# A change to a kernel

A Trainium2 kernel in raw Bass. Each change is traced through the code before it is run; then its result is given, and at the end why.

## The inputs

The reference program's inputs, by name, type and shape:

~~~text
x: float32 [64, 64, 256]
cond_1024: float32 [64, 256]
L0_cond_weight: float32 [512, 512]
L0_cond_bias: float32 [512]
L1_cond_gate_w: float32 [768, 4]
L1_cond_gate_b: float32 [4]
L1_cond_time_w: float32 [256, 8]
L1_cond_time_b: float32 [8]
L1_cond_ew1: float32 [4, 256, 1024]
L1_cond_eb1: float32 [4, 1024]
L1_cond_ew2: float32 [4, 1024, 256]
L1_cond_eb2: float32 [4, 256]
L1_cond_sw1: float32 [256, 1024]
L1_cond_sb1: float32 [1024]
L1_cond_sw2: float32 [1024, 256]
L1_cond_sb2: float32 [256]
~~~

## The kernel

This version passes the check below. Parts that the changes do not touch are left out, as marked.

~~~python
from contextlib import ExitStack
import concourse.bass as bass
from concourse import mybir
F32 = mybir.dt.float32
F32R = mybir.dt.float32r
BF16 = mybir.dt.bfloat16
I32 = mybir.dt.int32
ALU = mybir.AluOpType
ACT = mybir.ActivationFunctionType
AX_X = mybir.AxisListType.X
P = 128
B = 64
T = 64
D = 256
K = D // P
E = 4
HID = 1024
NCH = HID // P
GT = 8
NG = T // GT
NS = NG + 1
QT = 4
SLOTS = 8
WIDE = 12
LAST = 10
HEAD = T // 3
PROP = T - 2 * HEAD
EARLY = [0, 5, 10]
IN_RANGE = "a slot holds the number of the one batch that took it, or 0 or 1"
PHASES = [(0, 0, LAST), (1, 0, 6), (1, 6, LAST)]
LOW_LAG = 3
MAXG = (2 * B + (SLOTS - 1) * E + 3) // SLOTS
NSLOT = MAXG * WIDE
PIECE = 512
KEEP = 448
WCOLS = K * HID
RING = 3
ORDER = [E, 0, 3, 1, 2]
RUNS = [(0, 1, T, T), (0, 2, 2 * HEAD, PROP), (HEAD, 1, T, T - HEAD), (0, 1, T, T)]
TOKS = [n * length for _, n, _, length in RUNS]
MASKED_EXPERT, MASKED_STEP = 1, HEAD
PROP_AT = 2 * HEAD
assert PROP == HEAD + 1
RUN_OF = [0, 0, 3, 1, 2]
WEIGHTS_OF = [1, 1, 2, 3, 4]
LOADS = [2, None, 3, 4, None]
NQ = len(RUN_OF)
END = NQ - 1
SHORT = 5
SPLIT, SPLIT_E = 3, 2
assert RUN_OF[SPLIT] == ORDER[SPLIT_E + 1] == MASKED_EXPERT
PER = [SLOTS, SHORT, SLOTS, WIDE, LAST]
PAIR = 2 * WIDE - 1
COLS = [TOKS[e] * p - (PROP if q == SPLIT else 0) for q, (e, p) in enumerate(zip(RUN_OF, PER))]
MANY = 4096
LESS = SLOTS - SHORT
FEWEST = 3
NC, NJ = 7, 8
def over(values, n):
    return [v for v in values if v < B] + [MANY] * (n - sum(v < B for v in values))
GROUP_AT = [over([SLOTS * j - LESS * a for j in range(FEWEST + a // 3, B)], NC) for a in (1, 2, 3)]
# ... lines 62 to 64 left out
NCNT = len(GROUP_AT)
FIRST_RUN = [[-1, 1, 1, 0, 0, 0, FEWEST + 1 - LESS], [1, 0, 0, 0, 0, 0, FEWEST], [1, 0, 0, 1, 0, 0, FEWEST + 1],
             [1, 0, 0, 1, 1, 0, FEWEST + 2], [1, 0, 0, 1, 1, 1, FEWEST + 3]]
START_OF = [[0] * (NCNT + 1), *FIRST_RUN[1:4], FIRST_RUN[0], FIRST_RUN[4]]
COL_OF = [0, 4, 1, 2, 3, 5]
JUMP_AT = [[SLOTS * j for j in range(1, NJ + 1)], over([SLOTS * j for j in range(1, B)], NJ),
           over([PAIR * j for j in range(1, B)], NJ), over([LAST * j for j in range(1, B)], NJ)]
JUMP = [WIDE - SLOTS, WIDE - SLOTS, 1, WIDE - LAST]
CUT_AT = [j * PAIR + WIDE - 1 for j in range(3)]
assert CUT_AT[-1] + PAIR >= B and COLS[SPLIT] <= 512
POS_AT, LIST_AT = 2, 5
C_FIRST = [2, 3, 0, 1]
FIRST_PIECES = [0, 2, 4, 1, 3, 5, 6, 7]
PIECE_AT = {3: [0], 4: [1], 5: [2, 3], 6: [4], 7: [5], GT: [6], GT + 1: [7]}
PUT_OFF = [[], [], [], [0, 1], [2, 3], [4, 5], [6, 7], [8, 9], [10, 11], [12, 13], [14, 15], [16, 17],
           [18, 20], [19, 21], [22], [23]]
X_PARTS = [[0, 1], [2], [3], []]
X_HIGH_AT = {1: [GT, GT + 1], 2: [GT + 2, GT + 3]}
DVE_LOW = {6: 2, 7: 5, 8: SLOTS}
BOUNDS_AT = {9: (1, 2), 10: (3, 4), 11: (5,)}
C_TRI = 0
C_IOTA = C_TRI + B
C_BIDX = C_IOTA + NSLOT
C_EIGHTS = C_BIDX + 1
C_TIE = C_EIGHTS + NCNT * NC
C_CUM = C_TIE + E * E
C_JUMP = C_CUM + (NQ + 1) * (NCNT + 1)
C_BY = C_JUMP + E * NJ
C_CUT = C_BY + E
C_MASK = C_CUT + len(CUT_AT)
C_END = C_MASK + WIDE + 1
S_B1, S_B2, S_GW, S_TW, S_GB, S_TB, S_B0 = 0, 40, 50, 74, 90, 94, 102
S_END = 106
def cond_resid_kernel(nc, x, w0, w_exp, small, consts, out):
    ctx = ExitStack()
    with ctx:
        def sb(name, shape, dt=F32):
            return ctx.enter_context(nc.sbuf_tensor(name, shape, dt))
        def psum(name, shape):
            return ctx.enter_context(nc.psum_tensor(name, shape, F32))
        def sem(name):
            return ctx.enter_context(nc.semaphore(name))
# ... lines 107 to 113 left out
        wh = y_all[:].bitcast(BF16).rearrange("p (i k n) -> p i k n", i=3, k=K)
        y_w = y_all[:, 0:1024].rearrange("p (k n) -> p k n", k=K)
        agg = y_all[:, 640:640 + 3 * K * B].rearrange("p (i k b) -> p i k b", i=3, k=K)
        pick = y_all[0:B, 0:NSLOT]
        pick_w = y_all[0:B, NSLOT:2 * NSLOT]
        raw_w0 = acc[:, 0, 32:64, :].rearrange("p t b -> p (t b)").rearrange("p (k n) -> p k n", n=2 * D)
        stage = sb("stage", [P, RING, PIECE])
        g_f = sb("g_f", [P, 2, 512])
        g_hi = sb("g_hi", [P, 2, 512], F32R)
        g_lo = sb("g_lo", [P, 2, 512], F32R)
        uc = sb("uc", [P, 2, K, B])
        d_t = sb("d_t", [P, K, B])
        first = sb("first", [P, S_END + 2 * K * B])
        par = first[:, 0:S_END]
        h_f = first[:, S_END:S_END + 2 * K * B].rearrange("p (i k b) -> p i k b", i=2, k=K)
        h_r = sb("h_r", [P, K, B])
        h_b = sb("h_b", [P, 3, K, B], BF16)
        seg = sb("seg", [P, 3, K, B])
        con = sb("con", [P, C_END])
        turn = sb("turn", [P, 2])
        gs = sb("gs", [P, 96])
        w_col, w_bias = gs[:, 0:LAST], gs[:, LAST:2 * LAST]
        bias_z = gs[:, 82:82 + 2 * K]
        silu = con[:, 0:K * B]
        rest = g_f
        cmp_c = h_r[:, 0, 0:NCNT * NC].rearrange("p (e s) -> p e s", s=NC)
        cmp_j = h_r[0:B, 0, 0:E * NJ].rearrange("p (e s) -> p e s", s=NJ)
        ones_f = d_t[:].rearrange("p k b -> p (k b)")
        cum = h_r[:, 1, 0:(NQ + 1) * (NCNT + 1)].rearrange("p (q e) -> p q e", q=NQ + 1)
        slot_w = uc[:].rearrange("p i k b -> p (i k b)")[:, 0:NSLOT]
        slot_b = h_f[0:1].rearrange("p i k b -> p (i k b)")[:, 0:WIDE + NSLOT].bitcast(I32)
        starts = gs[:, 30:30 + NQ + 1].bitcast(I32)
        zy = psum("zy", [P, 3 * K, 512])
        zb = zy[:, 0:4].rearrange("p (i a) (m t b) -> p i a m t b", i=2, m=2, t=QT)
        hp = [psum(f"hp{i}", [P, 512]) for i in range(2)]
        yp = [zy[:, 4 + k] for k in range(K)]
        gp, lists = zy[:, 0], zy[:, 1]
        y_rest = zy[:, 0]
        y_last = [zy[:, 2 + k] for k in range(K)]
        mod_f = gs[0:B, 0:8]
        logit = gs[0:B, 8:12]
        nmax = gs[0:B, 12:13]
        ex = gs[0:B, 13:17]
        esum = gs[0:B, 17:18]
        score = gs[0:B, 18:22]
# ... lines 159 to 171 left out
        before = gs[0:B, 86:86 + E]
        cut = gs[0:B, 90:91]
# ... lines 174 to 187 left out
        c_done, tanh_c = sem("c_done"), sem("tanh_c")
        z_done, tanh_done, d_done, q_done, h_done = (sem(n) for n in ("z_done", "tanh_done", "d_done", "q_done", "h_done"))
        h1_done, hr_done, h2_done, h3_done = (sem(n) for n in ("h1_done", "hr_done", "h2_done", "h3_done"))
        x1_sum, x1_hi, x1a_hi, x1_done, seg_done = (sem(n) for n in ("x1_sum", "x1_hi", "x1a_hi", "x1_done", "seg_done"))
        l1_done, l2_done, part_done, y_read = sem("l1_done"), sem("l2_done"), sem("part_done"), sem("y_read")
        gelu_done, ghi_done, glo_done = sem("gelu_done"), sem("ghi_done"), sem("glo_done")
        silu_t, silu_done, mod_mm = sem("silu_t"), sem("silu_done"), sem("mod_mm")
        agg_done, gate_mm, nmax_done, exp_done = sem("agg_done"), sem("gate_mm"), sem("nmax_done"), sem("exp_done")
        sel_done, pos_mm, starts_done, pick_done, list_mm, batches_done = (
            sem(n) for n in ("sel_done", "pos_mm", "starts_done", "pick_done", "list_mm", "batches_done"))
        pick_w_done, weight_mm = sem("pick_w_done"), sem("weight_mm")
        dve_math = sem("dve_math")
        gather_done, yw_done, add_done = sem("gather_done"), sem("yw_done"), sem("add_done")
        head_ready, out_ready = sem("head_ready"), sem("out_ready")
        col_done, w_ready, yw_last = sem("col_done"), sem("w_ready"), sem("yw_last")
        NP = 2 * WCOLS // PIECE
        def w_of(i):
            return w_buf[i % 2]
        def kept(part, j, n):
            return w_of(E + 1)[:, part, j * KEEP:j * KEEP + n]
        def chunk_of(j, n, keep):
            if keep:
                return kept(0, j, n), kept(1, j, n)
            return g_hi[:, j % 2, 0:n], g_lo[:, j % 2, 0:n]
        def raw_of(j, n, keep):
            if keep and j % 4 >= 2:
                return stage[:, j % 2, 0:n]
            return g_f[:, j % 2, 0:n]
        def group_bounds(eng, which=range(1, NQ + 1)):
            eng.wait_ge(starts_done, 1)
            return [eng.value_load(starts[0:1, COL_OF[q]:COL_OF[q] + 1], min_val=0, max_val=MAXG) for q in which]
        def y_bank(r):
            return [zy[:, bass.ds(((r + 1) % 2) * K + 2 + k, 1), :].rearrange("p i n -> p (i n)") for k in range(K)]
        def steps_of(q):
            if isinstance(q, int) and q in (0, NS - 1):
                return slice(0, QT) if q == 0 else slice(T - QT, T)
            return bass.ds(q * GT - QT, GT)
        def width(q):
            return (QT if isinstance(q, int) and q in (0, NS - 1) else GT) * B
        def chunk_at(g, i):
            return (g - 1, i + QT) if i < QT else (g, i - QT)
        def first_chunks(i):
            return {QT + 1: [0, 1], QT + 2: [2], QT + 3: [3]}.get(i, [])
        def piece_at(n):
            c = FIRST_PIECES[n] if n < NP else n % NP
            return slice(c * PIECE, (c + 1) * PIECE)
        def pieces_at(j):
            return [[], [0], [1], [2], [3], [4], [5], [6, 7]][j]
        def tokens_of(t, e, b):
            first, n, step, length = RUNS[e]
            v = t[..., first:first + n * length, bass.ds(b, 1)]
            if len(v.shape) == 5:
                v = v.rearrange("p s k (i t) b -> p (s k) i (t b)", i=n)
            else:
                v = v.rearrange("p k (i t) b -> p k i (t b)", i=n)
            return bass.AP(v.tensor, v.offset, [list(v.ap[0]), list(v.ap[1]), [step * B, n], [B, length]])
        def half_of(t, par, b):
            v = t[..., bass.ds(par * PROP_AT, PROP), bass.ds(b, 1)]
            if len(v.shape) == 5:
                return v.rearrange("p s k t b -> p (s k) (t b)")
            return v.rearrange("p k t b -> p k (t b)")
        def slot_cols(q, s):
            n = TOKS[RUN_OF[q]]
            return slice(s * n, COLS[q] if s == PER[q] - 1 else (s + 1) * n)
        def masked_steps(t):
            v = t[:, :, MASKED_STEP:MASKED_STEP + 1]
            return bass.AP(v.tensor, v.offset, [list(v.ap[0]), list(v.ap[1]), [TOKS[MASKED_EXPERT], WIDE]])
        block = ctx.enter_context(nc.Block())
        @block.sync
        def _(sp):
            sp.dma_start(raw_w0[:, K:2 * K], w0[:, K * 2 * D:2 * K * 2 * D].rearrange("p (k n) -> p k n", k=K)).then_inc(s_wh, 16)
            sp.dma_start(acc[:, :, 0:QT], x[:, :, 0:QT]).then_inc(s_x0, 16)
            sp.dma_start(acc[:, :, QT:GT], x[:, :, QT:GT]).then_inc(s_x4, 16)
            sp.dma_start(acc[:, :, GT:T // 2], x[:, :, GT:T // 2]).then_inc(s_x1, 16)
            for n in range(len(ORDER) * NP):
                if n == RING:
                    sp.wait_ge(wx_split, K)
                    sp.wait_ge(wh_split, K)
                    sp.wait_ge(raw_read, 1)
                    sp.dma_start(acc[:, :, T // 2:T], x[:, :, T // 2:T]).then_inc(s_x2, 16)
                    sp.dma_start(con[:], consts).then_inc(s_con, 16)
                if n >= RING:
                    sp.wait_ge(piece_done, n - RING + 1)
                sp.dma_start(stage[:, n % RING], w_exp[ORDER[n // NP], :, piece_at(n)]).then_inc(piece_in[n % RING], 16)
            sp.wait_ge(head_ready, 1)
            sp.dma_start(out[:, :, 0:HEAD], acc[:, :, 0:HEAD]).then_inc(s_out, 16)
            for k in range(K):
                sp.wait_ge(out_ready, k + 1)
                sp.dma_start(out[:, k, HEAD:T], acc[:, k, HEAD:T]).then_inc(s_out, 16)
            sp.wait_ge(s_out, 16 * (1 + K))
        @block.gpsimd
        def _(pool):
            def x_low(s):
                pool.tensor_tensor(x_hl[:, 1, :, bass.ds(s, 1), :], acc[:, :, bass.ds(s, 1), :],
                                   x_hl[:, 0, :, bass.ds(s, 1), :].bitcast(F32), ALU.subtract).then_inc(xs_done, 1)
            def split_x(s, own):
                pool.tensor_copy(x_hl[:, 0, :, bass.ds(s, 1), :], acc[:, :, bass.ds(s, 1), :]).then_inc(xs_hi, 1)
                pool.wait_ge(xs_hi, own)
                x_low(s)
            def add_h(s, i, late=False):
                a = acc[:, :, bass.ds(s, 1), :].rearrange("p k t b -> p k (t b)")
                hi = x_hl[:, 0, :, bass.ds(s, 1), :].rearrange("p k t b -> p k (t b)")
                lo = x_hl[:, 1, :, bass.ds(s, 1), :].rearrange("p k t b -> p k (t b)")
                pool.wait_ge(h3_done if late else h_done, s + 2)
                pool.tensor_tensor(hi, a, h_f[:, 1 - i % 2], ALU.add).then_inc(x1_hi, 1)
                pool.tensor_tensor(a, a, h_f[:, 1 - i % 2], ALU.add).then_inc(x1_sum, 1)
                pool.wait_ge(x1_sum, s + 1)
                pool.tensor_tensor(lo, a, hi.bitcast(F32), ALU.subtract).then_inc(x1_done, 1)
            def head_sum(s):
                a = acc[:, :, s, :]
                pool.wait_ge(h3_done, s + 2)
                pool.tensor_tensor(a, a, h_f[:, 1 - s % 2], ALU.add).then_inc(x1_sum, 1)
            def head_low(s):
                pool.wait_ge(x1a_hi, s + 1)
                pool.tensor_tensor(x_hl[:, 1, :, s, :], acc[:, :, s, :], x_hl[:, 0, :, s, :].bitcast(F32),
                                   ALU.subtract).then_inc(x1_done, 1)
            def add_seg(s, nth):
                a = acc[:, :, bass.ds(s, 1), :].rearrange("p k t b -> p k (t b)")
                sg = seg[:, bass.ds((s * 3 + 2) // 64, 1)].rearrange("p s k b -> p (s k) b")
                pool.wait_ge(seg_done, nth)
                pool.tensor_tensor(sg, sg, a, ALU.add).then_inc(seg_done, 1)
# ... lines 309 to 347 left out
            for c in range(T - QT, NS * NCH):
# ... lines 349 to 353 left out
                if c >= T - QT + 2:
                    pool.wait_ge(l2_done, c - 1)
                pool.wait_ge(ghi_done, c + 1)
                pool.tensor_tensor(g_lo[:, c % 2, 0:n], g_f[:, c % 2, 0:n], g_hi[:, c % 2, 0:n].bitcast(F32),
# ... lines 358 to 383 left out
        def first_z(a):
            return hp[a][:, 0:2 * K * B].rearrange("p (k t b) -> p k t b", k=K, t=2)
        def z_of(s, i, buf, a):
            if isinstance(s, int) and s < 2:
                return first_z(a)[:, :, s]
            return zb[:, buf, a, :, i % QT, :]
        @block.scalar
        def _(act):
            def seed(buf, done):
                act.activation(zy[:, 2 * buf:2 * buf + 2].rearrange("p a (m n) -> p (a m) n", m=K),
                               bias_z.unsqueeze(2).to_broadcast([P, 2 * K, QT * B]), ACT.Copy).then_inc(done, 1)
            def seed_next(a):
                act.activation(zb[:, 0, a, :, 2:QT].rearrange("p m t b -> p m (t b)"),
                               bias_z[:, a * K:(a + 1) * K].unsqueeze(2).to_broadcast([P, K, (QT - 2) * B]), ACT.Copy).then_inc(seeded_next, 1)
            def seed_half(buf, a, done):
                act.activation(zy[:, 2 * buf + a].rearrange("p (m n) -> p m n", m=K),
                               bias_z[:, a * K:(a + 1) * K].unsqueeze(2).to_broadcast([P, K, QT * B]), ACT.Copy).then_inc(done, 1)
            def tanh(s, i, buf):
                act.wait_ge(c_done, s + 1)
                act.activation(uc[:, 1], z_of(s, i, buf, 1), ACT.Tanh).then_inc(tanh_c, 1)
                act.wait_ge(z_done, s + 1)
                act.activation(uc[:, 0], z_of(s, i, buf, 0), ACT.Tanh, scale=0.5).then_inc(tanh_done, 1)
                if i % QT == QT - 1:
                    act.wait_ge(tanh_c, s + 1)
                    act.wait_ge(tanh_done, s + 1)
                    seed(buf, seeded)
            def gelu_chunk(g, j, e, n, very_first=False, keep=False):
                c = g * NCH + j
                act.wait_ge(l1_done, c + 1)
                if not very_first:
                    act.wait_ge(glo_done, c - 3 if keep and j >= 2 else c - 1)
                act.activation(raw_of(j, n, keep), hp[j % 2][:, 0:n], ACT.Gelu_apprx_tanh,
                               bias=par[:, S_B1 + e * NCH + j:S_B1 + e * NCH + j + 1]).then_inc(gelu_done, 1)
                act.wait_ge(gelu_done, c + 1)
                if keep:
                    act.wait_ge(l2_done, c - NCH + 1)
                elif not very_first:
                    act.wait_ge(l2_done, c - 1)
                act.activation(chunk_of(j, n, keep)[0], raw_of(j, n, keep), ACT.Copy).then_inc(ghi_done, 1)
            def x_high(t):
                act.activation(x_hl[:, 0, :, t, :], acc[:, :, t, :], ACT.Copy).then_inc(xa_hi, 1)
            def piece_high(n):
                act.wait_ge(piece_in[n % RING], 16 * (n // RING + 1))
                act.activation(w_of(n // NP)[:, 0, piece_at(n)], stage[:, n % RING], ACT.Copy).then_inc(piece_hi, 1)
            act.dma_start(first[:, 0:S_END + K * B], small).then_inc(s_first, 16)
            act.dma_start(raw_w0[:, 0:K], w0[:, 0:K * 2 * D].rearrange("p (k n) -> p k n", k=K)).then_inc(s_wx, 16)
            act.wait_ge(warm_ready, 1)
            act.activation(gs[:, 64:65], gs[:, 65:66], ACT.Gelu_apprx_tanh)
            act.wait_ge(s_first, 16)
            act.activation(uc[:, 0], h_f[:, 0], ACT.Tanh, scale=0.5).then_inc(silu_t, 1)
            act.wait_ge(opened, 1)
            act.activation(hp[1][:, 0:2 * K * B].rearrange("p (k n) -> p k n", k=K),
                           par[:, S_B0 + K:S_B0 + 2 * K].unsqueeze(2).to_broadcast([P, K, 2 * B]), ACT.Copy).then_inc(seeded_first, 1)
            act.wait_ge(s_wh, 16)
            for k in range(K):
                act.activation(wh[:, 0, k], raw_w0[:, K + k], ACT.Copy).then_inc(wh_first, 1)
            act.wait_ge(bias_ready, 1)
            act.wait_ge(opened, 2)
            seed_next(1)
            for k in range(K):
                act.wait_ge(wh_rest, k + 1)
                act.activation(wh[:, 1, k], rest[:, k], ACT.Copy).then_inc(wh_mid, 1)
            for i in range(GT):
                tanh(i, i, i // QT)
                if i == 0:
                    seed_next(0)
                    act.wait_ge(s_wx, 16)
                    for k in range(K):
                        act.activation(wx[:, 0, k], raw_w0[:, k], ACT.Copy).then_inc(wx_hi, 1)
                if i == 1:
                    act.wait_ge(s_x4, 16)
                    act.activation(x_hl[:, 0, :, QT:GT], acc[:, :, QT:GT], ACT.Copy).then_inc(x4_hi, 1)
                    act.wait_ge(opened, 3)
                    seed_half(1, 0, seeded_next)
# ... lines 458 to 462 left out
                if i:
                    act.wait_ge(x1_sum, i)
                    act.activation(x_hl[:, 0, :, i - 1, :], acc[:, :, i - 1, :], ACT.Copy).then_inc(x1a_hi, 1)
                for n in PIECE_AT.get(i, []):
                    piece_high(n)
# ... lines 468 to 489 left out
            for c in range(T - QT, NS * NCH):
                if c == T - QT + 1:
                    act.wait_ge(nmax_done, 1)
                    act.activation(ex, logit, ACT.Exp, bias=nmax).then_inc(exp_done, 1)
                gelu_chunk(c // NCH, c % NCH, E, width(c // NCH))
            sv = [0] + group_bounds(act)
            for q in range(NQ):
                e = RUN_OF[q]
                n = COLS[q]
                with act.Fori(sv[q], sv[q + 1]) as r:
                    if q < END and LOADS[q] is None:
                        for j in range(NCH):
                            gelu_chunk(r + NS, j, e, n)
                    elif q < END:
                        with act.If(sv[q] < r):
                            for j in range(NCH):
                                gelu_chunk(r + NS, j, e, n)
                        with act.Else():
                            for j in range(NCH):
                                gelu_chunk(r + NS, j, e, n)
                                if pieces_at(j) == [0]:
                                    act.wait_ge(l2_done, (r + NS) * NCH)
                                for m in pieces_at(j):
                                    piece_high(LOADS[q] * NP + m)
                    else:
                        for j in range(NCH):
                            if j == 2:
                                act.wait_ge(piece_done, len(ORDER) * NP)
                            gelu_chunk(r + NS, j, e, n, keep=True)
            n = TOKS[RUN_OF[END]]
            act.wait_ge(w_ready, 1)
            for i in range(1, len(PHASES)):
                k, a, b = PHASES[i]
                if i < len(PHASES) - 1:
                    act.wait_ge(part_done, (sv[NQ] + NS) * 2)
                else:
                    act.wait_ge(l2_done, (sv[NQ] + NS) * NCH)
                for s in range(a, b):
                    c = slice(s * n, (s + 1) * n)
                    bank = y_rest if i == 2 else zy[:, bass.ds((sv[NQ] % 2) * K + 2 + k, 1), :].rearrange("p i n -> p (i n)")
                    act.activation(y_w[:, k, c], bank[:, c], ACT.Identity, bias=w_bias[:, s:s + 1],
                                   scale=w_col[:, s:s + 1]).then_inc(yw_last, 1)
        @block.vector
        def _(dve):
            count = [0]
            def link(ins):
                count[0] += 1
                ins.then_inc(dve_math, 1)
                dve.wait_ge(dve_math, count[0])
            def split_lo(g, j, n, keep=False):
                c = g * NCH + j
                hi, lo = chunk_of(j, n, keep)
                dve.wait_ge(ghi_done, c + 1)
                dve.tensor_tensor(lo, raw_of(j, n, keep), hi.bitcast(F32), ALU.subtract).then_inc(glo_done, 1)
            def piece_low(n):
                w = w_of(n // NP)
                dve.wait_ge(piece_hi, n + 1)
                dve.tensor_tensor(w[:, 1, piece_at(n)], stage[:, n % RING], w[:, 0, piece_at(n)].bitcast(F32),
                                  ALU.subtract).then_inc(piece_done, 1)
            def split_state(s, h):
                dve.wait_ge(h1_done, s + 2)
                dve.wait_ge(h_done, s + 2)
                dve.tensor_tensor(h_b[:, 1], h, h_b[:, 0], ALU.subtract).then_inc(h2_done, 1)
                dve.tensor_tensor(h_r[:], h, h_b[:, 0], ALU.subtract).then_inc(hr_done, 1)
                dve.wait_ge(hr_done, s + 2)
                dve.wait_ge(h2_done, s + 2)
                dve.tensor_tensor(h_b[:, 2], h_r[:], h_b[:, 1], ALU.subtract).then_inc(h3_done, 1)
            def cell(s, i, first=False):
# ... lines 558 to 562 left out
                dve.scalar_tensor_tensor(out=d_t[:], in0=uc[:, 0], scalar=1.0, in1=d_t[:],
                                         op0=ALU.add, op1=ALU.mult).then_inc(q_done, 1)
                dve.wait_ge(q_done, s + 1)
                dve.scalar_tensor_tensor(out=h_b[:, 0], in0=d_t[:], scalar=0.5, in1=uc[:, 1],
                                         op0=ALU.mult, op1=ALU.add).then_inc(h1_done, 1)
                if not first:
                    dve.wait_ge(x1_sum, s - 1)
                dve.scalar_tensor_tensor(out=h_f[:, 1 - i % 2], in0=d_t[:], scalar=0.5, in1=uc[:, 1],
                                         op0=ALU.mult, op1=ALU.add).then_inc(h_done, 1)
                split_state(s, h_f[:, 1 - i % 2])
            def shared_out(g, y):
                dve.wait_ge(l2_done, (g + 1) * NCH)
                dve.wait_ge(x1_done, T if isinstance(g, int) and g == NS - 1 else g * GT + QT)
                for k in range(K):
                    a = acc[:, k, steps_of(g), :].rearrange("p t b -> p (t b)")
                    last = dve.scalar_tensor_tensor(out=a, in0=y[k][:, 0:width(g)], scalar=par[:, S_B2 + E * K + k:S_B2 + E * K + k + 1],
                                                    in1=a, op0=ALU.add, op1=ALU.add)
                last.then_inc(y_read, 1)
            dve.memset(gs[:, 65:66], 0.0).then_inc(warm_ready, 1)
            dve.wait_ge(s_first, 16)
            dve.tensor_scalar(bias_z[:, 0:K], par[:, S_B0:S_B0 + K], 1.0, None, ALU.add)
            dve.tensor_copy(bias_z[:, K:2 * K], par[:, S_B0 + K:S_B0 + 2 * K]).then_inc(bias_ready, 1)
            dve.wait_ge(opened, 1)
            dve.tensor_scalar(hp[0][:, 0:2 * K * B].rearrange("p (k n) -> p k n", k=K),
                              par[:, S_B0:S_B0 + K].unsqueeze(2).to_broadcast([P, K, 2 * B]), 1.0, None, ALU.add).then_inc(seeded_first, 1)
            for state in (h_done, h1_done, h2_done, hr_done, h3_done):
                dve.sem_inc(state, 1)
            dve.sem_inc(xs_done, QT)
            dve.wait_ge(silu_t, 1)
            link(dve.scalar_tensor_tensor(out=uc[:, 1], in0=uc[:, 0], scalar=1.0, in1=h_f[:, 0], op0=ALU.add, op1=ALU.mult))
            dve.tensor_scalar(silu, uc[:, 1], 0.5, None, ALU.mult).then_inc(silu_done, 1)
            for k in range(K):
                dve.wait_ge(wh_first, k + 1)
# ... lines 596 to 643 left out
            def gate_means():
                dve.wait_ge(seg_done, T + 1)
                dve.memset(ones_f, 1.0)
                link(dve.tensor_tensor(agg[:, 1], seg[:, 0], seg[:, 2], ALU.add))
                link(dve.tensor_tensor(agg[:, 0], agg[:, 1], seg[:, 1], ALU.add))
                link(dve.tensor_tensor(agg[:, 2], seg[:, 1], seg[:, 2], ALU.add))
                link(dve.tensor_scalar(agg[:, 0], agg[:, 0], 1.0 / T, None, ALU.mult))
                dve.tensor_scalar(agg[:, 1:3], agg[:, 1:3], 1.0 / (HEAD + PROP), None, ALU.mult).then_inc(agg_done, 1)
            def gate_logits():
                dve.wait_ge(gate_mm, 1)
                link(dve.tensor_tensor(logit, gp[0:B, 0:E], par[0:B, S_GB:S_GB + E], ALU.add))
                link(dve.scalar_tensor_tensor(out=logit, in0=mod_f[:, 0:E], scalar=1.0, in1=logit, op0=ALU.add, op1=ALU.mult))
                link(dve.tensor_tensor(logit, logit, mod_f[:, E:2 * E], ALU.add))
                link(dve.tensor_reduce(nmax, logit, AX_X, ALU.max))
                dve.tensor_scalar(nmax, nmax, -1.0, None, ALU.mult).then_inc(nmax_done, 1)
            def gate_choice():
                dve.wait_ge(exp_done, 1)
# ... lines 661 to 670 left out
                link(dve.tensor_reduce(rank, rank4, AX_X, ALU.add))
                dve.tensor_scalar(sel, rank, 1.5, None, ALU.is_lt).then_inc(sel_done, 1)
                dve.wait_ge(sel_done, 1)
                link(dve.tensor_tensor(wsel, sel, score, ALU.mult))
# ... lines 675 to 716 left out
            def gate_weights():
                link(dve.tensor_scalar(pick_w, iota, gslot[:, 0:1], wsel[:, 0:1], ALU.is_equal, ALU.mult))
                for q in range(1, E):
                    link(dve.tensor_scalar(cmp_w, iota, gslot[:, q:q + 1], wsel[:, q:q + 1], ALU.is_equal, ALU.mult))
                    link(dve.tensor_tensor(pick_w, pick_w, cmp_w, ALU.add))
                link(dve.tensor_scalar(cmp_w, iota, gslot2, wsel[:, SPLIT_E:SPLIT_E + 1], ALU.is_equal, ALU.mult))
                dve.tensor_tensor(pick_w, pick_w, cmp_w, ALU.add).then_inc(pick_w_done, 1)
            def gather_first():
# ... lines 725 to 728 left out
                for j, upto in DVE_LOW.items():
                    for s in range(at, upto):
                        dst = xg[:, 0, :, :, s * n:(s + 1) * n].rearrange("p s k (a n) -> p (s k) a n", a=RUNS[RUN_OF[0]][1])
                        last = dve.tensor_copy(dst, tokens_of(x_hl, RUN_OF[0], bs[s]))
                    if upto == SLOTS:
                        last.then_inc(gather_done, 1)
                    at, c = upto, T - QT + j
                    dve.wait_ge(glo_done, c)
                    split_lo(c // NCH, c % NCH, width(c // NCH))
            dve.wait_ge(s_con, 16)
            iota = con[0:B, C_IOTA:C_IOTA + NSLOT]
            gate_means()
            gate_logits()
            gate_choice()
            gate_slots()
            dve.wait_ge(list_mm, 1)
            parity = con[0:1, C_IOTA:C_IOTA + 2].unsqueeze(1).to_broadcast([1, NSLOT // 2, 2])
            dve.tensor_tensor(slot_b[0:1, WIDE:WIDE + NSLOT].rearrange("p (a n) -> p a n", n=2),
                              lists[0:1, 0:NSLOT].rearrange("p (a n) -> p a n", n=2), parity, ALU.max).then_inc(batches_done, 1)
            dve.wait_ge(batches_done, 1)
            gather_first()
            shared_out(NS - 2, yp)
            gate_weights()
            sv = [0] + group_bounds(dve)
            def weigh_phase(r, q, i):
                e, n = RUN_OF[q], TOKS[RUN_OF[q]]
                k, a, b = PHASES[i]
                bank = y_rest if i == 2 else y_bank(r)[k]
                dve.scalar_tensor_tensor(
                    out=y_w[:, k, a * n:b * n].rearrange("p (s n) -> p s n", n=n),
                    in0=bank[:, a * n:b * n].rearrange("p (s n) -> p s n", n=n),
                    scalar=par[:, S_B2 + e * K + k:S_B2 + e * K + k + 1],
                    in1=slot_w[:, bass.ds(r * WIDE + a, b - a)].unsqueeze(2).to_broadcast([P, b - a, n]),
                    op0=ALU.add, op1=ALU.mult).then_inc(yw_done, 1)
            def weigh(r, q):
                e, n, per = RUN_OF[q], TOKS[RUN_OF[q]], PER[q] - (q == SPLIT)
                dve.wait_ge(l2_done, (r + NS + 1) * NCH)
                dve.wait_ge(add_done, (r + 1) * WIDE + 1)
                if q == END:
                    for i in range(len(PHASES)):
                        weigh_phase(r, q, i)
                else:
                    ws = slot_w[:, bass.ds(r * WIDE, per)].unsqueeze(2).to_broadcast([P, per, n])
                    for k in range(K):
                        b2 = par[:, S_B2 + e * K + k:S_B2 + e * K + k + 1]
                        last = dve.scalar_tensor_tensor(
                            out=y_w[:, k, 0:per * n].rearrange("p (s n) -> p s n", n=n),
                            in0=y_bank(r)[k][:, 0:per * n].rearrange("p (s n) -> p s n", n=n),
                            scalar=b2, in1=ws, op0=ALU.add, op1=ALU.mult)
                        if q == SPLIT:
                            last = dve.scalar_tensor_tensor(
                                out=y_w[:, k, per * n:COLS[q]], in0=y_bank(r)[k][:, per * n:COLS[q]], scalar=b2,
                                in1=slot_w[:, bass.ds(r * WIDE + per, 1)].to_broadcast([P, COLS[q] - per * n]),
                                op0=ALU.add, op1=ALU.mult)
                        last.then_inc(yw_done, k + 1)
                dve.wait_ge(yw_done, (r + 1) * len(PHASES))
                if q == SPLIT:
                    keep = con[:, C_MASK:C_END][:, bass.ds((r - sv[q]) % 2, WIDE)]
                    dve.tensor_tensor(masked_steps(y_w), masked_steps(y_w), keep.unsqueeze(1).to_broadcast([P, K, WIDE]),
                                      ALU.mult).then_inc(y_read, 1)
                else:
                    dve.sem_inc(y_read, 1)
            def order_add(done, s):
                dve.wait_ge(add_done, done + (s if s < 2 else s - 1))
            def batches(at, n):
                return nc.values_load_multi_w_load_instructions(slot_b[0:1, bass.ds(at, n)], engines=(mybir.EngineType.DVE,), min_val=0, max_val=B - 1,
                                                                  skip_runtime_bounds_check_because=IN_RANGE)[1]
            def add_slots(r, q, slots):
                group = r - 1
                e = RUN_OF[q]
                bs = batches(r * WIDE + slots[0], len(slots))
                for s, b in zip(slots, bs):
                    if s == 0:
                        dve.wait_ge(y_read, r + NS)
                    order_add(r * WIDE + 1, s)
                    src = y_w[:, :, slot_cols(q, s)]
                    if q == SPLIT and s == WIDE - 1:
                        dst = half_of(acc, (group - sv[q]) % 2, b)
                    else:
                        dst = tokens_of(acc, e, b)
                        src = src.rearrange("p k (a n) -> p k a n", a=RUNS[e][1])
                    dve.tensor_tensor(dst, dst, src, ALU.add).then_inc(add_done, 1 if s < PER[q] - 1 else WIDE - s)
            def slots_at(q, per, i):
                cuts = [min((3 if q == END else 2) * c, per) for c in range(NCH)]
                return list(range(cuts[i], cuts[i + 1])) if i + 1 < len(cuts) else []
            def finish_last(r, q, bs):
                e, n = RUN_OF[q], TOKS[RUN_OF[q]]
                dve.wait_ge(add_done, (r + 1) * WIDE + 1)
                dve.tensor_copy(w_col, slot_w[:, bass.ds(r * WIDE, LAST)]).then_inc(col_done, 1)
                dve.wait_ge(col_done, 1)
                dve.tensor_scalar(w_bias, w_col, par[:, S_B2 + e * K + 1:S_B2 + e * K + 2], None, ALU.mult).then_inc(w_ready, 1)
                for i, (k, a, b) in enumerate(PHASES):
                    if i == 0:
                        dve.wait_ge(part_done, (r + NS) * 2 + 1)
                        weigh_phase(r, q, i)
                        dve.wait_ge(yw_done, r * len(PHASES) + 1)
                    for s in range(a, b):
                        if i:
                            dve.wait_ge(yw_last, s + 1)
                        if s or k == 0:
                            order_add((r + 1 + k) * WIDE + 1, s)
                        dst = tokens_of(acc[:, k:k + 1], e, bs[s])
                        src = y_w[:, k:k + 1, s * n:(s + 1) * n].rearrange("p k (a n) -> p k a n", a=RUNS[e][1])
                        dve.tensor_tensor(dst, dst, src, ALU.add).then_inc(add_done, 1 if s < LAST - 1 else WIDE - s)
                    if b == LAST:
                        dve.wait_ge(add_done, (r + 2 + k) * WIDE + 1)
                        dve.sem_inc(out_ready, 1)
            n0 = COLS[0]
            dve.wait_ge(glo_done, NS * NCH)
            split_lo(NS, 0, n0)
            shared_out(NS - 1, y_last)
            dve.wait_ge(y_read, NS)
            dve.sem_inc(add_done, WIDE + 1)
            split_lo(NS, 1, n0)
            dve.wait_ge(weight_mm, 1)
            dve.tensor_copy(slot_w[:], lists[:, NSLOT:2 * NSLOT])
            last_bs = []
            for q in range(NQ):
                n = COLS[q]
                keep = q == END
                with dve.Fori(sv[q], sv[q + 1]) as r:
                    with dve.If(sv[q] < r):
                        for j in range(2, NCH):
                            split_lo(r + NS, j, n, keep)
                            if slots_at(q, PER[q], j - 2):
                                add_slots(r, q, slots_at(q, PER[q], j - 2))
                    with dve.Else():
                        for j in range(2, NCH):
                            split_lo(r + NS, j, n, keep)
                            i = j - 2 if q == END else j - 3
                            if q and i >= 0 and slots_at(q, PER[q - 1], i):
                                add_slots(r, q - 1, slots_at(q, PER[q - 1], i))
                            if q == END and j == NCH - 2:
                                dve.wait_ge(add_done, (r + 1) * WIDE + 1)
                                dve.sem_inc(head_ready, 1)
                            if LOADS[q] is not None:
                                for m in (pieces_at(1) if j == 2 else []) + pieces_at(j):
                                    piece_low(LOADS[q] * NP + m)
                    with dve.If(r + 1 < sv[q + 1]):
                        split_lo(r + NS + 1, 0, n, keep)
                        weigh(r, q)
                        split_lo(r + NS + 1, 1, n, keep)
                    with dve.Else():
                        if q < END:
                            nn, keep_next = COLS[q + 1], q + 1 == END
                            split_lo(r + NS + 1, 0, nn, keep_next)
                            weigh(r, q)
                            split_lo(r + NS + 1, 1, nn, keep_next)
                        else:
                            finish_last(r, q, last_bs)
                if q + 1 < len(EARLY):
                    last_bs += batches(sv[NQ] * WIDE + EARLY[q], EARLY[q + 1] - EARLY[q])
        @block.tensor
        def _(pe):
            def mm(out_, lhsT, rhs, start, stop=False):
                return pe.matmul(out_, lhsT=lhsT, rhs=rhs, start=start, stop=stop, skip_group_check=True)
            def x_part(s, buf, m):
                c = slice(m * P, (m + 1) * P)
                o = zb[:, buf, m // 2, m % 2].rearrange("p t b -> p (t b)")
                for k in range(K):
                    hi = x_hl[:, 0, k, bass.ds(s, QT), :]
                    lo = x_hl[:, 1, k, bass.ds(s, QT), :]
                    mm(o, wx[:, 0, k, c], hi, False)
                    mm(o, wx[:, 1, k, c], hi, False)
                    mm(o, wx[:, 0, k, c], lo, False)
            def x_next(w, part, ms):
                for m in ms:
                    o = zb[:, 1, m // 2, m % 2].rearrange("p t b -> p (t b)")
                    for k in range(K):
                        mm(o, wx[:, w, k, m * P:(m + 1) * P], x_hl[:, part, k, QT:GT, :], False)
            def x_direct(s, m):
                z = first_z(m // 2) if s == 0 else zb[:, 0, m // 2, :, s:s + 2]
                for k in range(K):
                    last = mm(z[:, m % 2].rearrange("p t b -> p (t b)"), raw_w0[:, k, m * P:(m + 1) * P],
                              acc[:, k, s:s + 2].rearrange("p t b -> p (t b)"), False, k == K - 1)
                return last
# ... lines 905 to 918 left out
            def h_part(s, i, buf):
                for a, ready in enumerate((h1_done, h2_done, h3_done)):
                    pe.wait_ge(ready, s + 1)
                    for m in C_FIRST:
                        o = z_of(s, i, buf, m // 2)[:, m % 2]
                        for k in range(K):
                            for b in range(3 - a):
                                last = mm(o, wh[:, b, k, m * P:(m + 1) * P], h_b[:, a, k], False, a == 2)
                        if a == 2 and m == 2 * K - 1:
                            last.then_inc(c_done, 1)
                last.then_inc(z_done, 1)
            def layer1(g, j, w, src, n, very_first=False):
                c = g * NCH + j
                if not very_first:
                    pe.wait_ge(gelu_done, c - 1)
                for k in range(K):
                    o = k * HID + j * P
                    hi, lo = src(0, k), src(1, k)
                    mm(hp[j % 2][:, 0:n], w[:, 0, o:o + P], hi, k == 0)
                    mm(hp[j % 2][:, 0:n], w[:, 1, o:o + P], hi, False)
                    last = mm(hp[j % 2][:, 0:n], w[:, 0, o:o + P], lo, False, k == K - 1)
                last.then_inc(l1_done, 1)
            def layer2(g, j, w, y, n):
                c = g * NCH + j
                pe.wait_ge(ghi_done, c + 1)
                for m in range(K):
                    o = WCOLS + j * D + m * P
                    mm(y[m][:, 0:n], w[:, 0, o:o + P], g_hi[:, j % 2, 0:n], j == 0)
                    mm(y[m][:, 0:n], w[:, 1, o:o + P], g_hi[:, j % 2, 0:n], False)
                pe.wait_ge(glo_done, c + 1)
                for m in range(K):
                    o = WCOLS + j * D + m * P
                    last = mm(y[m][:, 0:n], w[:, 0, o:o + P], g_lo[:, j % 2, 0:n], False, j == NCH - 1)
                    if j == NCH - 1 and m == 0:
                        last.then_inc(part_done, 2)
                last.then_inc(l2_done, 1)
            def phase_hi(i, j, w, y, n):
                k, a, b = PHASES[i]
                o = WCOLS + j * D + k * P
                c = slice(a * n // LAST, b * n // LAST)
                for part in range(2):
                    mm(y[i][:, c], w[:, part, o:o + P], kept(0, j, n)[:, c], j + part == 0)
            def phase_lo(i, j, w, y, n):
                k, a, b = PHASES[i]
                o = WCOLS + j * D + k * P
                c = slice(a * n // LAST, b * n // LAST)
                return mm(y[i][:, c], w[:, 0, o:o + P], kept(1, j, n)[:, c], False, j == NCH - 1)
            def group_src(g):
                return lambda part, k: x_hl[:, part, k, steps_of(g), :]
            y0 = yp
            pe.wait_ge(seg_done, 1)
            none = seg[:].rearrange("p s k b -> p (s k b)").bitcast(BF16)
            for i, bank in enumerate([hp[0], hp[1], zy[:, 4], zy[:, 5], zy[:, 0], zy[:, 1]] + [zy[:, 2], zy[:, 3]] * 5):
                last = mm(bank[:, 0:512], none[:, 0:P], none[:, 0:512], True, True)
                if i in (1, 5, 15):
                    last.then_inc(opened, 1)
            def steps(g, last_group=False):
                head = g if isinstance(g, int) and g < 2 else None
                for i in range(GT):
                    s = g * GT + i
                    if head == 0 and i == 0:
                        first_step()
                    else:
# ... lines 982 to 1040 left out
                    else:
                        if i == QT + 2 and head != 0:
                            pe.wait_ge(y_read, g)
                        layer2(g, i - QT - 2, w_of(0), y0, width(g))
            steps(0)
# ... lines 1046 to 1050 left out
            for c in range(T - QT, NS * NCH):
# ... lines 1052 to 1057 left out
                if j == POS_AT:
                    pe.wait_ge(sel_done, 1)
                    mm(gp[:, 2 * E:3 * E], ones_f[0:B], sel, True, True)
                    mm(gp[0:B, E:2 * E], con[0:B, C_TRI:C_TRI + B], sel, False, True).then_inc(pos_mm, 1)
                q = (c - 2) // NCH
                layer2(q, (c - 2) % NCH, w_of(0), y_last if q == NS - 1 else y0, width(q))
# ... lines 1064 to 1071 left out
                if j == LIST_AT:
                    pe.wait_ge(pick_done, 1)
                    mm(lists[0:1, 0:NSLOT], con[0:B, C_BIDX:C_BIDX + 1], pick, True, True).then_inc(list_mm, 1)
            def src_of(r, n):
                return lambda part, k: xg[:, bass.ds(r % 2, 1), part, k, 0:n].rearrange("p i n -> p (i n)")
            def turnover(r, i, n, w, y, r2, n2, w2):
                if n2:
                    pe.wait_ge(piece_done, i * NP + NP // 2)
                    pe.wait_ge(gather_done, r2 + 2)
                for j in range(2):
                    if n2:
                        layer1(r2 + NS, j, w2, src_of(r2, n2), n2)
                    layer2(r + NS, NCH - 2 + j, w, y, n)
            def turnover_halves(r, i, n, w, y, more):
# ... lines 1086 to 1096 left out
                for j in range(NCH - LOW_LAG, NCH):
                    pe.wait_ge(glo_done, (r + NS) * NCH + j + 1)
                    last = phase_lo(0, j, w, y, n)
                last.then_inc(part_done, 1)
                for j in range(NCH):
                    if j >= 2:
                        phase_hi(1, j, w, y, n)
                    last = phase_lo(1, j, w, y, n)
                last.then_inc(part_done, 1)
                pe.wait_ge(y_read, r + NS)
                for j in range(NCH):
                    phase_hi(2, j, w, y, n)
                    phase_lo(2, j, w, y, n).then_inc(l2_done, 1)
            n0 = COLS[0]
            turnover(-1, 1, width(NS - 1), w_of(0), y_last, 0, n0, w_of(1))
            pe.wait_ge(pick_w_done, 1)
            mm(lists[:, NSLOT:2 * NSLOT], ones_f[0:B], pick_w, True, True).then_inc(weight_mm, 1)
            for q in range(NQ):
                n = COLS[q]
                i = WEIGHTS_OF[q]
                w = w_of(i)
                with pe.Fori(sv[q], sv[q + 1]) as r:
                    y = y_bank(r) + [y_rest]
                    for j in range(2, NCH):
                        layer1(r + NS, j, w, src_of(r, n), n)
                        if j == 2:
                            pe.wait_ge(y_read, r + NS - 1)
                            pe.wait_ge(piece_done, (i + 1) * NP)
                        if q < END:
# ... lines 1126 to 1142 left out
def kernel(**inputs):
# ... lines 1144 to 1146 left out
    def rows(a, n):
        a = np.asarray(a)
        return np.ascontiguousarray(a.reshape(n, P, -1).transpose(1, 0, 2).reshape(P, -1))
# ... lines 1150 to 1158 left out
    b2 = np.concatenate([rows(a, K) for a in [*g[pre + "eb2"], g[pre + "sb2"]]], axis=1)
    routed = np.array(ORDER[1:])
    both = np.concatenate([routed, E + routed])
# ... lines 1162 to 1178 left out
    for name, a in (("x", x), ("w0", w0), ("w_exp", w_exp), ("small", small), ("consts", consts)):
        a = np.ascontiguousarray(a)
        arrays[f"in_{name}"] = a
        args.append(nc.dram_tensor(f"in_{name}", a.shape, mybir.dt.from_np(a.dtype), kind="ExternalInput").ap())
    args.append(nc.dram_tensor("out_y", (P, K, T, B), F32, kind="ExternalOutput").ap())
# ... lines 1184 to 1188 left out
~~~

## The check

Each version is built for the chip and then run in the instruction-level simulator with its race detector on. The run must end, and the outputs must be finite and agree with the reference within bounds. A version can fail by a data race, a semaphore race, a deadlock, NaN or inf, wrong values, a read of memory that it has not written, or a refusal by the build. The simulator fills memory that was never written with NaN and refuses most reads of bytes that still belong to an earlier tile. The race detector takes semaphore waits and drains, with what follows from them, as order. Queue order serves between TensorE's matmuls and transposes, except in the row-tile case below; on another engine it does not order a compute instruction's write after an earlier compute instruction's read, whatever the distance. It also counts as data races, when nothing orders them, two engines on one PSUM bank and 32-partition quadrant, reads included; two matmuls from different row tiles of one tiling mode into one bank and quadrant; and two Pool instructions in which different Q7 cores both read or both write the same 16 partitions, the cores being counted from each operand's start partition. A wait on an engine's compute instruction covers its earlier compute instructions. Most reads of SBUF or PSUM bytes last written under another tensor's name are refused, padding included.

## Change 1, to the kernel above

~~~diff
--- before.py
+++ after.py
@@ -132,7 +132,8 @@
         con = sb("con", [P, C_END])
         turn = sb("turn", [P, 2])
         gs = sb("gs", [P, 96])
-        w_col, w_bias = gs[:, 0:LAST], gs[:, LAST:2 * LAST]
+        w_col = gs[:, 0:LAST]
+        w_bias = gs[:, 60:60 + K * LAST].rearrange("p (k s) -> p k s", k=K)
         bias_z = gs[:, 82:82 + 2 * K]
         silu = con[:, 0:K * B]
         rest = g_f
@@ -203,6 +204,8 @@
         NP = 2 * WCOLS // PIECE
         def w_of(i):
             return w_buf[i % 2]
+        def half(a, b):
+            return (a + b) // 2
         def kept(part, j, n):
             return w_of(E + 1)[:, part, j * KEEP:j * KEEP + n]
         def chunk_of(j, n, keep):
@@ -517,17 +520,16 @@
                                 act.wait_ge(piece_done, len(ORDER) * NP)
                             gelu_chunk(r + NS, j, e, n, keep=True)
             n = TOKS[RUN_OF[END]]
-            act.wait_ge(w_ready, 1)
-            for i in range(1, len(PHASES)):
-                k, a, b = PHASES[i]
+            act.wait_ge(w_ready, K)
+            for i, (k, a, b) in enumerate(PHASES):
                 if i < len(PHASES) - 1:
-                    act.wait_ge(part_done, (sv[NQ] + NS) * 2)
+                    act.wait_ge(part_done, (sv[NQ] + NS) * 2 - 1 + i)
                 else:
                     act.wait_ge(l2_done, (sv[NQ] + NS) * NCH)
-                for s in range(a, b):
+                for s in range(half(a, b), b):
                     c = slice(s * n, (s + 1) * n)
                     bank = y_rest if i == 2 else zy[:, bass.ds((sv[NQ] % 2) * K + 2 + k, 1), :].rearrange("p i n -> p (i n)")
-                    act.activation(y_w[:, k, c], bank[:, c], ACT.Identity, bias=w_bias[:, s:s + 1],
+                    act.activation(y_w[:, k, c], bank[:, c], ACT.Identity, bias=w_bias[:, k, s:s + 1],
                                    scale=w_col[:, s:s + 1]).then_inc(yw_last, 1)
         @block.vector
         def _(dve):
@@ -750,9 +752,10 @@
             shared_out(NS - 2, yp)
             gate_weights()
             sv = [0] + group_bounds(dve)
-            def weigh_phase(r, q, i):
+            def weigh_phase(r, q, i, upto=None):
                 e, n = RUN_OF[q], TOKS[RUN_OF[q]]
                 k, a, b = PHASES[i]
+                b = upto or b
                 bank = y_rest if i == 2 else y_bank(r)[k]
                 dve.scalar_tensor_tensor(
                     out=y_w[:, k, a * n:b * n].rearrange("p (s n) -> p s n", n=n),
@@ -809,22 +812,28 @@
                         src = src.rearrange("p k (a n) -> p k a n", a=RUNS[e][1])
                     dve.tensor_tensor(dst, dst, src, ALU.add).then_inc(add_done, 1 if s < PER[q] - 1 else WIDE - s)
             def slots_at(q, per, i):
-                cuts = [min((3 if q == END else 2) * c, per) for c in range(NCH)]
+                cuts = [min((4 if q == END else 2) * c, per) for c in range(NCH)]
                 return list(range(cuts[i], cuts[i + 1])) if i + 1 < len(cuts) else []
             def finish_last(r, q, bs):
                 e, n = RUN_OF[q], TOKS[RUN_OF[q]]
                 dve.wait_ge(add_done, (r + 1) * WIDE + 1)
                 dve.tensor_copy(w_col, slot_w[:, bass.ds(r * WIDE, LAST)]).then_inc(col_done, 1)
                 dve.wait_ge(col_done, 1)
-                dve.tensor_scalar(w_bias, w_col, par[:, S_B2 + e * K + 1:S_B2 + e * K + 2], None, ALU.mult).then_inc(w_ready, 1)
+                for k in range(K):
+                    dve.tensor_scalar(w_bias[:, k], w_col, par[:, S_B2 + e * K + k:S_B2 + e * K + k + 1], None, ALU.mult).then_inc(w_ready, 1)
+                by_act = 0
                 for i, (k, a, b) in enumerate(PHASES):
-                    if i == 0:
-                        dve.wait_ge(part_done, (r + NS) * 2 + 1)
-                        weigh_phase(r, q, i)
-                        dve.wait_ge(yw_done, r * len(PHASES) + 1)
+                    cut = half(a, b)
+                    if i < len(PHASES) - 1:
+                        dve.wait_ge(part_done, (r + NS) * 2 + 1 + i)
+                    else:
+                        dve.wait_ge(l2_done, (r + NS + 1) * NCH)
+                    weigh_phase(r, q, i, cut)
+                    dve.wait_ge(yw_done, r * len(PHASES) + 1 + i)
                     for s in range(a, b):
-                        if i:
-                            dve.wait_ge(yw_last, s + 1)
+                        if s >= cut:
+                            by_act += 1
+                            dve.wait_ge(yw_last, by_act)
                         if s or k == 0:
                             order_add((r + 1 + k) * WIDE + 1, s)
                         dst = tokens_of(acc[:, k:k + 1], e, bs[s])
@@ -858,7 +867,7 @@
                             i = j - 2 if q == END else j - 3
                             if q and i >= 0 and slots_at(q, PER[q - 1], i):
                                 add_slots(r, q - 1, slots_at(q, PER[q - 1], i))
-                            if q == END and j == NCH - 2:
+                            if q == END and j == 4:
                                 dve.wait_ge(add_done, (r + 1) * WIDE + 1)
                                 dve.sem_inc(head_ready, 1)
                             if LOADS[q] is not None:
~~~

### Trace

1. The diff, in order.
   - `w_bias` moves from `gs[:, 10:20]` to `gs[:, 60:80]`, viewed as [P, 2, 10].
   - `half(a, b)` is new and gives the integer midpoint.
   - ACT tail: the `w_ready` wait rises from 1 to K = 2. The loop now covers all three phases, with `part_done` targets `(sv[NQ] + NS) * 2 - 1 + i`. Slots run from `half(a, b)` to b, and the bias is `w_bias[:, k, s:s + 1]`.
   - `weigh_phase` gains `upto`.
   - `slots_at`: 4 slots per step instead of 3 when q is END.
   - `finish_last`: two `w_bias` writes. In every phase the DVE weighs a..cut and the ACT cut..b; `yw_last` is counted by `by_act`.
   - The `head_ready` point moves from j = 6 to j = 4.

2. Numbers. `PHASES = [(0, 0, LAST), (1, 0, 6), (1, 6, LAST)]` gives cuts 5, 3 and 8. The DVE takes slots 0-4, 0-2, 6-7; the ACT takes 5-9, 3-5, 8-9. The END run is `RUNS[2]`, with n = 43 and `COLS[END]` = 430. Columns of `y_w` for one k never overlap between the two engines within a phase.

3. `w_bias` at columns 60 to 79. The printed neighbours are `starts` at 30-35, the warm-up cells 64 and 65, `bias_z` at 82-85, `before` at 86-89 and `cut` at 90. Cells 64 and 65 are used by the opening Gelu, whose completion long precedes the last group. Other views of `gs` lie in left-out lines, so an overlap there stays undecided. Columns 60-79 are written by the DVE before the ACT reads them: each `tensor_scalar` raises `w_ready` by 1, and `act.wait_ge(w_ready, K)` needs both. `w_col` is covered too, since `col_done` is waited on before them. The bias operand is [P, 1] and stays legal.

4. `slots_at` at END. In the Else branch the previous run is q = 3 with `PER` 12. The cuts are 0, 4, 8, 12, 12 and on, so j = 2 adds slots 0-3, j = 3 adds 4-7 and j = 4 adds 8-11. Does `head_ready` at j = 4 come too soon? `add_slots` is issued before `if q == END and j == 4:`, and the wait is `add_done >= (r + 1) * WIDE + 1`. Slot 11 is the last, with increment WIDE - 11 = 1, so the count reaches the target exactly. END itself touches steps from HEAD on (`(HEAD, 1, T, T - HEAD)`), so the output DMA of steps 0 to HEAD does not meet later adds. In the If branch per is 10: cuts 0, 4, 8, 10, ending at j = 4. These close.

5. Semaphore targets in the tail. With r = sv[NQ] - 1, the ACT's `part_done` target for i = 0 is (r + 1 + NS) * 2 - 1 = (r + NS) * 2 + 1, the same as the DVE's; for i = 1 both are (r + NS) * 2 + 2. The printed `turnover_halves` lines increment `part_done` once after phase 0 and once after phase 1. Phase 2 waits on `l2_done` at (r + NS + 1) * 8 on both engines. These agree.

6. `yw_done` stands at 3r before the tail, because each earlier `weigh` adds 1 + 2 and an END `weigh` adds three ones. The tail's weights bring 3r + 1, 3r + 2 and 3r + 3, matching `r * len(PHASES) + 1 + i`. `yw_last` gets 5, 3, 2 increments from one engine; `by_act` counts 1-5, 6-8, 9-10. No count is short, and no wait runs in a circle: the ACT never waits for anything the DVE does after `w_ready`.

7. Old `y_w` data. Could the ACT overwrite `y_w` while the previous group's adds still read it? `finish_last` first waits `add_done >= (r + 1) * WIDE + 1`, and `w_ready` follows it, so the ACT's wait carries that order. Closed.

8. PSUM reads in phase 0. The DVE runs `dve.wait_ge(part_done, (r + NS) * 2 + 1 + i)` and then `weigh_phase(r, q, i, cut)`, whose input is `y_bank(r)[0]`, bank ((r + 1) % 2) * 2 + 2, columns 0 to 214. The ACT runs `act.wait_ge(part_done, (sv[NQ] + NS) * 2 - 1 + i)` and then reads `zy[:, bass.ds((sv[NQ] % 2) * K + 2 + k, 1), :]`. As sv[NQ] = r + 1, that is the same bank, columns 215 to 429, all 128 partitions. Does anything order the two reads?

9. Candidates for that order. The ACT's only waits are `w_ready` and `part_done`. `w_ready` is raised before the DVE's `weigh_phase`, so it says nothing of that read's end. On the DVE's side `dve.wait_ge(yw_last, by_act)` comes after `weigh_phase` has been issued, and only at s = 5. Nothing in the other direction exists: the ACT never waits on `yw_done`. Both engines are released by the same PE increment.

10. The Trainium skill's page on PSUM states that two engines on one bank and quadrant collide even when both only read and when the columns are disjoint. The check counts this likewise. The earlier code gave phase 0's bank to the DVE alone and phases 1 and 2 to the ACT alone, so splitting by slot inside a bank is what creates the overlap.

11. The same pair recurs. In phase 1 both read bank ((r + 1) % 2) * 2 + 3 after the same `part_done` value; in phase 2 both read bank 0 (`y_rest`) after the same `l2_done` value. The PE's phase 1 matmuls write a different bank from phase 0's readers, and phase 2 writes bank 0, so the PE adds no further pair here.

12. Weighing. The space and shape of operands give no refusal on the printed lines, and the counts lead to no deadlock. The values would be right if the reads did no harm: Identity gives scale * y + bias with bias = w * b2, equal to (y + b2) * w. The fault met first is the unordered DVE and ACT access to the phase 0 bank, present on every schedule because no semaphore links the two. The forecast is a data race as a PSUM bank conflict.

Verdict before the run: it fails with a data race (chance of passing: 3 in 100).

### Result

The version failed with a data race.

~~~text
PsumBankConflict: PSUM bank conflict (core 0): Activation READ(zy) and the earlier DVE READ(zy) both use PSUM bank 2, partitions 0-31, and nothing orders them: the earlier instruction is DVE instruction #933 and engine Activation is only synchronized with DVE instructions through #932.
Prior Instruction I-6030 : DVE TensorScalarPtr out=[dt.float32@y_all_set:[[1536, 128], [1, 215]]] in=[dt.float32@zy_set:R[DVE_tmp_6041][[3072, 128], [1, 215]], dt.float32@first_set+44:[[362, 128], [1, 1]], dt.float32@uc_set:R[DVE_tmp_6018][[256, 128], [1, 5], [0, 43]]] op0=AluOpType.add reverse0=False op1=AluOpType.mult reverse1=False apply_transpose=False is_tensor_scalar_addr=False is_scalar_tensor_tensor=True is_tensor_tensor_scan=False negate_second_output=False  update:S[yw_done]++1
Current Instruction I-2942 : ACT Activation out=[dt.float32@y_all_set+215:[[1536, 128], [1, 43]]] in=[dt.float32@zy_set:R[Activation_tmp_2940][[3072, 128], [1, 43]], dt.float32@gs_set+65:[[96, 128], [1, 1]], dt.float32@gs_set+5:[[96, 128], [1, 1]], 0] func=ActivationFunctionType.Identity  update:S[yw_last]++1
~~~

## Trying a fix

Steps 8 and 9 found this fault: DVE #933 (I-6030, 215 columns) is the phase 0 `weigh_phase`; Activation I-2942, writing `y_w` at +215, is slot 5. Both read bank 2. The ACT needs the DVE's completed read before its own, also in the two phases of step 11.

~~~diff
--- before.py
+++ after.py
@@ -527,4 +527,5 @@
                 else:
                     act.wait_ge(l2_done, (sv[NQ] + NS) * NCH)
+                act.wait_ge(w_ready, K + 1 + i)
                 for s in range(half(a, b), b):
                     c = slice(s * n, (s + 1) * n)
@@ -831,4 +832,5 @@
                     weigh_phase(r, q, i, cut)
                     dve.wait_ge(yw_done, r * len(PHASES) + 1 + i)
+                    dve.sem_inc(w_ready, 1)
                     for s in range(a, b):
                         if s >= cut:
~~~

The DVE raises `w_ready` to 3, 4 and 5 only after `yw_done` confirms each phase's read, and the ACT waits for exactly those counts. Each DVE increment precedes its waits on `yw_last`, so no circle forms. Later increments follow the counted ones, so `w_ready` brings no semaphore race. The next phase uses another bank. A `gs` overlap in left-out lines or a later hidden fault in the tail remains the main risk. Chance of passing: 88 in 100.

The patched version passed the check.

The pass confirms that the added waits order the two reads in all three phases, with `w_bias` still at `gs[:, 60:80]`; it was not run on a chip. The patch cures the fault. It gives up the overlap of the DVE's and the ACT's reads within each phase, but keeps the split by slot. Giving each engine whole banks would be another place to mend. The forecast's `gs` risk was a guess at left-out lines.

## Why change 1 failed

The rule is the Trainium skill's, on its PSUM page: accesses are kept apart by bank and quadrant, so disjoint columns do not help and reads count too. A shared wait on the PE releases both engines and orders neither. Before the change, each phase's bank had one reader in the tail.

The fault could also show on a chip: that page reports overlapping ScalarE and VectorE reads raising `PSUM_COLLISION`, mostly with wrong data. This kernel on a chip was not run.

The trace in hindsight. The forecast of the trace was right, and steps 8 and 9 decided it. The counts of steps 5 and 6 hold when recounted: 5, 3 and 2 ACT slots, `yw_done` from 3r + 1 to 3r + 3, and `part_done` at 2(r + NS) + 1 on both engines in phase 0.

The pairs of step 11 follow from the code, but the failing run stopped at the first conflict. The patched version orders all three phases, so its pass does not test those pairs unordered. Step 3 left open an overlap of `gs` columns 60-79 with views in left-out lines. The patched version keeps those columns and passes, so the check found no harmful overlap there; whether a left-out view shares them without harm stays unknown.

To carry over. When work on one PSUM bank is split by columns between ScalarE and VectorE, look for a semaphore that orders one engine's access after the other's, even where both only read; a shared wait on the producing matmul gives no such order.
